# A change to a kernel

A Trainium2 kernel in Tile. Each change is traced through the code before it is run; then its result is given, and at the end why.

## The inputs

From the reference program:

~~~python
kernel_name = 'mk_adaln_ffn_d1_seqx_r4_cd39a7'
~~~

The reference program's inputs, by name, type and shape:

~~~text
x: float32 [64, 64, 512]
itok_B_1_198: int32 [64]
L0_cond_weights: float32 [200, 64, 64]
L0_ffn_w_up: float32 [1024, 512]
L0_ffn_w_down: float32 [512, 1024]
~~~

## The kernel

This version passes the check below.

~~~python
from contextlib import ExitStack
import concourse.bass as bass
import concourse.tile as tile
from concourse import mybir
from concourse.masks import make_identity
from concourse._compat import with_exitstack
F32 = mybir.dt.float32
BF16 = mybir.dt.bfloat16
I32 = mybir.dt.int32
AF = mybir.ActivationFunctionType
ALU = mybir.AluOpType
AX = mybir.AxisListType
PSUM = bass.MemoryType.PSUM
F16 = mybir.dt.float16
P = 128
EPS = 1e-5
QB = 127.0
HALF = 1536.0
MAGIC = 12582912.0 + 0x6600
@with_exitstack
def adaln_ffn_kernel(
    ctx: ExitStack,
    tc: tile.TileContext,
    x: bass.AP,
    cond: bass.AP,
    cw: bass.AP,
    w_up: bass.AP,
    w_down: bass.AP,
    had: bass.AP,
    out: bass.AP,
):
    nc = tc.nc
    B, C, T = x.shape
    D = cw.shape[2]
    FF = w_up.shape[0]
    assert C == D == 64 and w_up.shape[1] == T
    NJ = T // P
    NF = FF // P
    NS = B * C // P
    SPG = 4
    TOK = SPG * P
    assert NJ == 4 and NF == 8 and NS % SPG == 0
    c1 = float(T) ** -0.5
    c2 = float(FF) ** -0.5
    xv = x.rearrange("(s b) c t -> s (b c) t", b=2)
    xcv = x.rearrange("(s b) c (a t) -> s (c a) b t", b=2, a=2)
    ov = out.rearrange("(s b) c t -> s (b c) t", b=2)
    cwv = cw.rearrange("s c d -> (s c) d")
    const = ctx.enter_context(tc.tile_pool(name="const", bufs=1))
    xcpool = ctx.enter_context(tc.tile_pool(name="xcpool", bufs=6))
    xrpool = ctx.enter_context(tc.tile_pool(name="xrpool", bufs=4))
    wpool = ctx.enter_context(tc.tile_pool(name="wpool", bufs=6))
    work = ctx.enter_context(tc.tile_pool(name="work", bufs=3))
    small = ctx.enter_context(tc.tile_pool(name="small", bufs=4))
    tokpool = ctx.enter_context(tc.tile_pool(name="tokpool", bufs=16))
    gpool = ctx.enter_context(tc.tile_pool(name="gpool", bufs=2))
    ps = ctx.enter_context(tc.tile_pool(name="ps", bufs=4, space=PSUM))
    pst = ctx.enter_context(tc.tile_pool(name="pst", bufs=2, space=PSUM))
    psz = ctx.enter_context(tc.tile_pool(name="psz", bufs=1, space=PSUM))
    hm = const.tile([P, P], F32, tag="hm")
    ident = const.tile([P, P], F16, tag="ident")
    ones = const.tile([P, P], F32, tag="ones")
    nc.vector.memset(ones, 1.0)
    cnd = const.tile([P, B], I32, tag="cnd")
    nc.sync.dma_start(cnd, cond.rearrange("(o n) -> o n", o=1).broadcast_to([P, B]))
    part_i = const.tile([P, 1], I32, tag="part_i")
    nc.gpsimd.iota(part_i, pattern=[[0, 1]], base=0, channel_multiplier=1)
    a_i = const.tile([P, 1], I32, tag="a_i")
    nc.vector.tensor_scalar(a_i, part_i, 1, None, ALU.bitwise_and)
    row_i = const.tile([P, 1], I32, tag="row_i")
    nc.vector.tensor_scalar(row_i, part_i, 1, None, ALU.logical_shift_right)
    row_f = const.tile([P, 1], F32, tag="row_f")
    nc.vector.tensor_copy(row_f, row_i)
    idx = const.tile([P, B], I32, tag="idx")
    nc.vector.tensor_scalar(idx, cnd, float(C), row_f, ALU.mult, ALU.add)
    sgn = const.tile([P, 1], F32, tag="sgn")
    nc.vector.tensor_scalar(sgn, a_i, -2.0, 1.0, ALU.mult, ALU.add)
    xc, xr, w2 = {}, {}, {}
    def load(s):
        xc[s] = xcpool.tile([P, 2, T // 2], F32, tag="xc", name=f"xc_{s}")
        nc.sync.dma_start(xc[s], xcv[s])
        w2[s] = wpool.tile([P, 2, P], F32, tag="w2", name=f"w2_{s}")
        for b in range(2):
            i = 2 * s + b
            nc.gpsimd.indirect_dma_start(
                out=w2[s][:, b, :D],
                out_offset=None,
                in_=cwv,
                in_offset=bass.IndirectOffsetOnAxis(ap=idx[:, i : i + 1], axis=0),
            )
    def load_residual(s):
        xr[s] = xrpool.tile([P, T], F32, tag="xr", name=f"xr_{s}")
        nc.sync.dma_start(xr[s], xv[s])
    wuT = const.tile([P, NJ, FF], BF16, tag="wuT")
    wdT = const.tile([P, NF, T], BF16, tag="wdT")
    CH = 4
    wraw = {}
    def load_weight(name, w):
        n, k = w.shape
        wraw[name] = gpool.tile([P, n // P, k], F32, tag="ga", name=f"raw_{name}")
        wv = w.rearrange("(a p) k -> p a k", p=P)
        na = n // P // CH
        for i in range(CH):
            sl = slice(i * na, (i + 1) * na)
            nc.sync.dma_start(wraw[name][:, sl], wv[:, sl])
    def weight_quant(name, wT):
        raw = wraw[name]
        na, k = raw.shape[1] // CH, raw.shape[2]
        part = small.tile([P, CH], F32, tag="part", name=f"part_{name}")
        for i in range(CH):
            nc.vector.tensor_reduce(
                part[:, i : i + 1],
                raw[:, i * na : (i + 1) * na].rearrange("p a k -> p (a k)"),
                AX.X,
                ALU.add,
                apply_absolute_value=True,
            )
        tot = ps.tile([P, 512], F32, tag="ps", name=f"tot_{name}")
        nc.tensor.matmul(tot[:, :CH], ones, part, start=True, stop=True)
        mean = small.tile([P, 1], F32, tag="mean", name=f"mean_{name}")
        nc.vector.tensor_reduce(mean, tot[:, :CH], AX.X, ALU.add)
        scale = const.tile([P, 1], F32, tag=f"scale_{name}", name=f"scale_{name}")
        nc.vector.tensor_scalar(scale, mean, 1.0 / (CH * na * P * k), EPS, ALU.mult, ALU.max)
        inv = small.tile([P, 1], F32, tag="inv", name=f"inv_{name}")
        nc.vector.reciprocal(inv, scale)
        for i in range(CH):
            sl = raw[:, i * na : (i + 1) * na]
            r = work.tile([P, na, k], F32, tag="wr", name=f"wr_{name}_{i}")
            nc.vector.tensor_scalar(r, sl, inv, MAGIC, ALU.mult, ALU.add)
            t = work.tile([P, na, k], F32, tag="wt", name=f"wt_{name}_{i}")
            nc.vector.tensor_scalar(t, r, MAGIC + 1.0, MAGIC - 1.0, ALU.min, ALU.max)
            tv = halves(t.rearrange("p a k -> p (a k)"))
            for a in range(na):
                pt = pst.tile([P, NF, P], F16, tag="pst", name=f"pt_{name}_{i}_{a}")
                for c in range(k // P):
                    o = a * k + c * P
                    nc.tensor.transpose(pt[:, c, :], tv[:, o : o + P], ident)
                f = i * na + a
                unhalf(wT[:, :, f * P : (f + 1) * P], pt[:, : k // P, :])
        return scale
    xb, yT, r1, qT = {}, {}, {}, {}
    tt, e2, kd = {}, {}, {}
    ga, g2, r2, q2T, osc = {}, {}, {}, {}, {}
    def halves(r):
        return r.bitcast(F16).rearrange("p (n h) -> p n h", h=2)[:, :, 0]
    def unhalf(dst, src):
        nc.scalar.activation(dst, src, AF.Copy, bias=-HALF)
    def butterfly(engine, dst, src):
        engine.tensor_tensor(dst[0], src[0], src[1], ALU.add)
        engine.tensor_tensor(dst[1], src[0], src[1], ALU.subtract)
    def prepare(s):
        xb[s] = work.tile([P, 2, 2, P], F32, tag="xb", name=f"xb_{s}")
        v = xc[s].rearrange("p b (j q) -> p b j q", j=2)
        butterfly(nc.gpsimd, [xb[s][:, :, i] for i in range(2)], [v[:, :, i] for i in range(2)])
        nc.gpsimd.tensor_scalar(w2[s][:, :, D:], w2[s][:, :, :D], sgn, 1.0, ALU.mult, ALU.mult)
    def condition(s):
        py = ps.tile([P, 2, 2, 2, D], F32, tag="ps", name=f"py_{s}")
        for b in range(2):
            for j in range(2):
                nc.tensor.matmul(
                    py[:, b, j].rearrange("p a d -> p (a d)"),
                    xb[s][:, b, j, :],
                    w2[s][:, b, :],
                    start=True,
                    stop=True,
                )
        yT[s] = work.tile([P, 4, 2, D], F32, tag="yT", name=f"yT_{s}")
        nc.scalar.copy(
            yT[s].rearrange("p c b d -> p b c d"), py.rearrange("p b j a d -> p b (j a) d")
        )
    def quantize(pz, n, qs, name):
        r = work.tile([P, n], F32, tag=f"r{n}", name=f"r_{name}")
        nc.scalar.activation(r, pz, AF.Copy, bias=MAGIC, scale=qs)
        return r
    def transform1(s):
        pz = ps.tile([P, T], F32, tag="ps", name=f"pz_{s}")
        for c in range(NJ):
            a, j = divmod(c, 2)
            nc.tensor.matmul(
                pz[:, c * P : (c + 1) * P],
                yT[s][:, j * 2 + a].rearrange("p b d -> p (b d)"),
                hm,
                start=True,
                stop=True,
            )
        am = small.tile([P, 1], F32, tag="am1", name=f"am1_{s}")
        nc.vector.tensor_reduce(am, pz, AX.X, ALU.max, apply_absolute_value=True)
        tt[s] = small.tile([P, 1], F32, tag="tt", name=f"tt_{s}")
        nc.vector.tensor_scalar(tt[s], am, 1.0 / QB, EPS / (QB * c1), ALU.mult, ALU.max)
        qs = small.tile([P, 1], F32, tag="qs1", name=f"qs1_{s}")
        nc.vector.reciprocal(qs, tt[s])
        r1[s] = quantize(pz, T, qs, f"1_{s}")
        e2[s] = tokpool.tile([P, 1], F32, tag="e2", name=f"e2_{s}")
        nc.gpsimd.tensor_scalar(e2[s], qs, qs, ke, ALU.mult, ALU.mult)
        kd[s] = tokpool.tile([P, 1], F32, tag="kd", name=f"kd_{s}")
        nc.gpsimd.tensor_scalar(kd[s], tt[s], tt[s], kc, ALU.mult, ALU.mult)
    def transpose1(s):
        g, p = divmod(s, SPG)
        if p == 0:
            qT[g] = gpool.tile([P, NJ, TOK], BF16, tag="qT", name=f"qT_{g}")
        pt = pst.tile([P, NF, P], F16, tag="pst", name=f"pt1_{s}")
        rv = halves(r1[s])
        for j in range(NJ):
            nc.tensor.transpose(pt[:, j, :], rv[:, j * P : (j + 1) * P], ident)
        unhalf(qT[g][:, :, p * P : (p + 1) * P], pt[:, :NJ, :])
    gf = {}
    def up(g, f):
        ph = ps.tile([P, TOK], F32, tag="ps", name=f"ph_{g}_{f}")
        for j in range(NJ):
            nc.tensor.matmul(
                ph, wuT[:, j, f * P : (f + 1) * P], qT[g][:, j, :], start=(j == 0), stop=(j == NJ - 1)
            )
        nc.scalar.activation(ph, ph, AF.Relu)
        gf[f] = work.tile([P, TOK], F32, tag="gf", bufs=4, name=f"gf_{g}_{f}")
        nc.scalar.activation(gf[f], ph, AF.Square)
    def mix_pair(g, f):
        if f == 0:
            ga[g] = gpool.tile([P, NF, TOK], F32, tag="ga", name=f"ga_{g}")
        h = NF // 2
        butterfly(nc.vector, [ga[g][:, f], ga[g][:, f + h]], [gf[f], gf[f + h]])
    def mix(s):
        g, p = divmod(s, SPG)
        v = ga[g][:, :, p * P : (p + 1) * P].rearrange("p (a b c) q -> p a b c q", a=2, b=2)
        gb = work.tile([P, NF, P], F32, tag="gb", name=f"gb_{s}")
        vb = gb.rearrange("p (a b c) q -> p a b c q", a=2, b=2)
        butterfly(nc.vector, [vb[:, :, i] for i in range(2)], [v[:, :, i] for i in range(2)])
        g2[s] = work.tile([P, NF, P], F32, tag="g2", name=f"g2_{s}")
        vb = gb.rearrange("p (a c) q -> p a c q", c=2)
        v2 = g2[s].rearrange("p (a c) q -> p a c q", c=2)
        butterfly(nc.vector, [v2[:, :, i] for i in range(2)], [vb[:, :, i] for i in range(2)])
    def transform2(s):
        pz = psz.tile([P, NF, P], F32, tag="psz", name=f"pz2_{s}")
        for f in range(NF):
            nc.tensor.matmul(pz[:, f, :], g2[s][:, f, :], hm, start=True, stop=True)
        pz = pz.rearrange("p f q -> p (f q)")
        am = small.tile([P, 1], F32, tag="am2", name=f"am2_{s}")
        nc.vector.tensor_reduce(am, pz, AX.X, ALU.max, apply_absolute_value=True)
        t2 = small.tile([P, 1], F32, tag="t2", name=f"t2_{s}")
        nc.vector.tensor_scalar(t2, am, 1.0 / QB, e2[s], ALU.mult, ALU.max)
        qs = small.tile([P, 1], F32, tag="qs2", name=f"qs2_{s}")
        nc.vector.reciprocal(qs, t2)
        r2[s] = quantize(pz, FF, qs, f"2_{s}")
        osc[s] = small.tile([P, 1], F32, tag="osc", name=f"osc_{s}")
        nc.gpsimd.tensor_scalar(osc[s], t2, kd[s], sd, ALU.mult, ALU.mult)
    def transpose2(s):
        pt = pst.tile([P, NF, P], F16, tag="pst", name=f"pt2_{s}")
        rv = halves(r2[s])
        for f in range(NF):
            nc.tensor.transpose(pt[:, f, :], rv[:, f * P : (f + 1) * P], ident)
        q2T[s] = work.tile([P, NF, P], BF16, tag="q2T", name=f"q2T_{s}")
        unhalf(q2T[s], pt)
    def down(s):
        po = ps.tile([P, T], F32, tag="ps", name=f"po_{s}")
        for f in range(NF):
            nc.tensor.matmul(po, q2T[s][:, f, :], wdT[:, f, :], start=(f == 0), stop=(f == NF - 1))
        ot = work.tile([P, T], F32, tag="ot", name=f"ot_{s}")
        nc.vector.scalar_tensor_tensor(ot, po, osc[s], xr[s], ALU.mult, ALU.add)
        nc.sync.dma_start(ov[s], ot)
    HEAD = SPG
    LOADS = 4
    load(0)
    nc.sync.dma_start(hm, had)
    make_identity(nc, ident)
    load(1)
    load_weight("up", w_up)
    for s in range(2, HEAD + LOADS):
        load(s)
    load_weight("down", w_down)
    su = weight_quant("up", wuT)
    ku = const.tile([P, 1], F32, tag="ku")
    nc.vector.tensor_scalar(ku, su, c1 * c2**0.5, None, ALU.mult)
    kc = const.tile([P, 1], F32, tag="kc")
    nc.vector.tensor_scalar(kc, ku, ku, None, ALU.mult)
    ke = const.tile([P, 1], F32, tag="ke")
    nc.vector.reciprocal(ke, kc)
    nc.vector.tensor_scalar(ke, ke, EPS / QB, None, ALU.mult)
    for s in range(HEAD):
        prepare(s)
        condition(s)
        transform1(s)
        transpose1(s)
    prepare(HEAD)
    condition(HEAD)
    sd = weight_quant("down", wdT)
    def valid(s):
        return 0 <= s < NS
    for k in range(NS + SPG + 3):
        g, p = divmod(k, SPG)
        ld, ah, mx, tr, dn = k + HEAD + LOADS, k + HEAD, k - SPG, k - SPG - 1, k - SPG - 2
        if valid(ld):
            load(ld)
        if valid(mx):
            load_residual(mx)
        if valid(tr):
            transform2(tr)
        if valid(ah):
            transform1(ah)
        if valid(ah + 1):
            prepare(ah + 1)
        if valid(k):
            up(g, p)
        if valid(dn):
            down(dn)
        if valid(tr):
            transpose2(tr)
        if valid(ah):
            transpose1(ah)
        if valid(ah + 1):
            condition(ah + 1)
        if valid(k):
            up(g, p + NF // 2)
            mix_pair(g, p)
        if valid(mx):
            mix(mx)
_INS = ["x", "itok_B_1_198", "L0_cond_weights", "L0_ffn_w_up", "L0_ffn_w_down"]
def kernel(**inputs):
    import numpy as np
    import concourse.bacc as bacc
    from concourse.bass_utils import run_bass_kernel_spmd
    had = np.ones((1, 1), np.float32)
    while had.shape[0] < P:
        had = np.block([[had, had], [had, -had]])
    nc = bacc.Bacc("TRN2", target_bir_lowering=False, num_devices=1)
    arrays = {f"in_{n}": np.ascontiguousarray(inputs[n]) for n in _INS}
    arrays["had"] = np.ascontiguousarray(had)
    args = [
        nc.dram_tensor(n, a.shape, mybir.dt.from_np(a.dtype), kind="ExternalInput").ap()
        for n, a in arrays.items()
    ]
    x = arrays["in_x"]
    args.append(nc.dram_tensor("out", x.shape, mybir.dt.from_np(x.dtype), kind="ExternalOutput").ap())
    with tile.TileContext(nc) as tc:
        adaln_ffn_kernel(tc, *args)
    r = run_bass_kernel_spmd(nc, [arrays], core_ids=[0])
    return r.results[0]["out"]
~~~

## The check

Each version is built for the chip and then run in the instruction-level simulator with its race detector on. The run must end, and the outputs must be finite and agree with the reference within bounds. A version can fail by a data race, a semaphore race, a deadlock, NaN or inf, wrong values, a read of memory that it has not written, or a refusal by the build. The simulator fills memory that was never written with NaN and refuses most reads of bytes that still belong to an earlier tile. Tile gives a tile its slot at its first write; tiles of one tag take their slots in the order in which the code first writes them, while other ready work may be reordered; a deadlock over slots is found when the kernel is built. The race detector takes semaphore waits and drains, with what follows from them, as order. Queue order serves between TensorE's matmuls and transposes, except in the row-tile case below; on another engine it does not order a compute instruction's write after an earlier compute instruction's read, whatever the distance. It also counts as data races, when nothing orders them, two engines on one PSUM bank and 32-partition quadrant, reads included; two matmuls from different row tiles of one tiling mode into one bank and quadrant; and two Pool instructions in which different Q7 cores both read or both write the same 16 partitions, the cores being counted from each operand's start partition. A wait on an engine's compute instruction covers its earlier compute instructions. Most reads of SBUF or PSUM bytes last written under another tensor's name are refused, padding included.

## Change 1, to the kernel above

~~~diff
--- before.py
+++ after.py
@@ -103,48 +103,56 @@
         for i in range(CH):
             sl = slice(i * na, (i + 1) * na)
             nc.sync.dma_start(wraw[name][:, sl], wv[:, sl])
-    def weight_quant(name, wT):
+    part, inv, wt = {}, {}, {}
+    def weight_sum(name, i):
         raw = wraw[name]
-        na, k = raw.shape[1] // CH, raw.shape[2]
-        part = small.tile([P, CH], F32, tag="part", name=f"part_{name}")
-        for i in range(CH):
-            nc.vector.tensor_reduce(
-                part[:, i : i + 1],
-                raw[:, i * na : (i + 1) * na].rearrange("p a k -> p (a k)"),
-                AX.X,
-                ALU.add,
-                apply_absolute_value=True,
-            )
+        na = raw.shape[1] // CH
+        if i == 0:
+            part[name] = small.tile([P, CH], F32, tag="part", name=f"part_{name}")
+        nc.vector.tensor_reduce(
+            part[name][:, i : i + 1],
+            raw[:, i * na : (i + 1) * na].rearrange("p a k -> p (a k)"),
+            AX.X,
+            ALU.add,
+            apply_absolute_value=True,
+        )
+    def weight_scale(name):
+        n = wraw[name].shape[1] * wraw[name].shape[2] * P
         tot = ps.tile([P, 512], F32, tag="ps", name=f"tot_{name}")
-        nc.tensor.matmul(tot[:, :CH], ones, part, start=True, stop=True)
+        nc.tensor.matmul(tot[:, :CH], ones, part[name], start=True, stop=True)
         mean = small.tile([P, 1], F32, tag="mean", name=f"mean_{name}")
         nc.vector.tensor_reduce(mean, tot[:, :CH], AX.X, ALU.add)
         scale = const.tile([P, 1], F32, tag=f"scale_{name}", name=f"scale_{name}")
-        nc.vector.tensor_scalar(scale, mean, 1.0 / (CH * na * P * k), EPS, ALU.mult, ALU.max)
-        inv = small.tile([P, 1], F32, tag="inv", name=f"inv_{name}")
-        nc.vector.reciprocal(inv, scale)
-        for i in range(CH):
-            sl = raw[:, i * na : (i + 1) * na]
-            r = work.tile([P, na, k], F32, tag="wr", name=f"wr_{name}_{i}")
-            nc.vector.tensor_scalar(r, sl, inv, MAGIC, ALU.mult, ALU.add)
-            t = work.tile([P, na, k], F32, tag="wt", name=f"wt_{name}_{i}")
-            nc.vector.tensor_scalar(t, r, MAGIC + 1.0, MAGIC - 1.0, ALU.min, ALU.max)
-            tv = halves(t.rearrange("p a k -> p (a k)"))
-            for a in range(na):
-                pt = pst.tile([P, NF, P], F16, tag="pst", name=f"pt_{name}_{i}_{a}")
-                for c in range(k // P):
-                    o = a * k + c * P
-                    nc.tensor.transpose(pt[:, c, :], tv[:, o : o + P], ident)
-                f = i * na + a
-                unhalf(wT[:, :, f * P : (f + 1) * P], pt[:, : k // P, :])
+        nc.vector.tensor_scalar(scale, mean, 1.0 / n, EPS, ALU.mult, ALU.max)
+        inv[name] = const.tile([P, 1], F32, tag=f"inv_{name}", name=f"inv_{name}")
+        nc.vector.reciprocal(inv[name], scale)
         return scale
-    xb, yT, r1, qT = {}, {}, {}, {}
-    tt, e2, kd = {}, {}, {}
-    ga, g2, r2, q2T, osc = {}, {}, {}, {}, {}
+    def weight_round(name, i):
+        raw = wraw[name]
+        na, k = raw.shape[1] // CH, raw.shape[2]
+        sl = raw[:, i * na : (i + 1) * na]
+        r = work.tile([P, na, k], F32, tag="wr", bufs=2, name=f"wr_{name}_{i}")
+        nc.vector.tensor_scalar(r, sl, inv[name], MAGIC, ALU.mult, ALU.add)
+        wt[name, i] = work.tile([P, na, k], F32, tag="wt", bufs=2, name=f"wt_{name}_{i}")
+        nc.vector.tensor_scalar(wt[name, i], r, MAGIC + 1.0, MAGIC - 1.0, ALU.min, ALU.max)
+    def weight_transpose(name, wT, i):
+        na, k = wraw[name].shape[1] // CH, wraw[name].shape[2]
+        tv = halves(wt[name, i].rearrange("p a k -> p (a k)"))
+        for a in range(na):
+            pt = pst.tile([P, NF, P], F16, tag="pst", name=f"pt_{name}_{i}_{a}")
+            for c in range(k // P):
+                o = a * k + c * P
+                nc.tensor.transpose(pt[:, c, :], tv[:, o : o + P], ident)
+            f = i * na + a
+            unhalf(wT[:, :, f * P : (f + 1) * P], pt[:, : k // P, :])
     def halves(r):
         return r.bitcast(F16).rearrange("p (n h) -> p n h", h=2)[:, :, 0]
     def unhalf(dst, src):
         nc.scalar.activation(dst, src, AF.Copy, bias=-HALF)
+    xb, py, yT, pz1, qs1, r1, pt1, qT = {}, {}, {}, {}, {}, {}, {}, {}
+    tt, e2, kd = {}, {}, {}
+    ph, gf, ga, gb, g2 = {}, {}, {}, {}, {}
+    pz2, qs2, t2, r2, pt2, q2T, osc, po = {}, {}, {}, {}, {}, {}, {}, {}
     def butterfly(engine, dst, src):
         engine.tensor_tensor(dst[0], src[0], src[1], ALU.add)
         engine.tensor_tensor(dst[1], src[0], src[1], ALU.subtract)
@@ -153,111 +161,129 @@
         v = xc[s].rearrange("p b (j q) -> p b j q", j=2)
         butterfly(nc.gpsimd, [xb[s][:, :, i] for i in range(2)], [v[:, :, i] for i in range(2)])
         nc.gpsimd.tensor_scalar(w2[s][:, :, D:], w2[s][:, :, :D], sgn, 1.0, ALU.mult, ALU.mult)
-    def condition(s):
-        py = ps.tile([P, 2, 2, 2, D], F32, tag="ps", name=f"py_{s}")
+    def cond_pe(s):
+        py[s] = ps.tile([P, 2, 2, 2, D], F32, tag="ps", name=f"py_{s}")
         for b in range(2):
             for j in range(2):
                 nc.tensor.matmul(
-                    py[:, b, j].rearrange("p a d -> p (a d)"),
+                    py[s][:, b, j].rearrange("p a d -> p (a d)"),
                     xb[s][:, b, j, :],
                     w2[s][:, b, :],
                     start=True,
                     stop=True,
                 )
+    def cond_act(s):
         yT[s] = work.tile([P, 4, 2, D], F32, tag="yT", name=f"yT_{s}")
         nc.scalar.copy(
-            yT[s].rearrange("p c b d -> p b c d"), py.rearrange("p b j a d -> p b (j a) d")
+            yT[s].rearrange("p c b d -> p b c d"), py[s].rearrange("p b j a d -> p b (j a) d")
         )
     def quantize(pz, n, qs, name):
         r = work.tile([P, n], F32, tag=f"r{n}", name=f"r_{name}")
         nc.scalar.activation(r, pz, AF.Copy, bias=MAGIC, scale=qs)
         return r
-    def transform1(s):
-        pz = ps.tile([P, T], F32, tag="ps", name=f"pz_{s}")
+    def h1_pe(s):
+        pz1[s] = ps.tile([P, T], F32, tag="ps", name=f"pz_{s}")
         for c in range(NJ):
             a, j = divmod(c, 2)
             nc.tensor.matmul(
-                pz[:, c * P : (c + 1) * P],
+                pz1[s][:, c * P : (c + 1) * P],
                 yT[s][:, j * 2 + a].rearrange("p b d -> p (b d)"),
                 hm,
                 start=True,
                 stop=True,
             )
+    def h1_dve(s):
         am = small.tile([P, 1], F32, tag="am1", name=f"am1_{s}")
-        nc.vector.tensor_reduce(am, pz, AX.X, ALU.max, apply_absolute_value=True)
+        nc.vector.tensor_reduce(am, pz1[s], AX.X, ALU.max, apply_absolute_value=True)
         tt[s] = small.tile([P, 1], F32, tag="tt", name=f"tt_{s}")
         nc.vector.tensor_scalar(tt[s], am, 1.0 / QB, EPS / (QB * c1), ALU.mult, ALU.max)
-        qs = small.tile([P, 1], F32, tag="qs1", name=f"qs1_{s}")
-        nc.vector.reciprocal(qs, tt[s])
-        r1[s] = quantize(pz, T, qs, f"1_{s}")
+        qs1[s] = small.tile([P, 1], F32, tag="qs1", name=f"qs1_{s}")
+        nc.vector.reciprocal(qs1[s], tt[s])
+    def h1_act(s):
+        r1[s] = quantize(pz1[s], T, qs1[s], f"1_{s}")
+    def h1_pool(s):
         e2[s] = tokpool.tile([P, 1], F32, tag="e2", name=f"e2_{s}")
-        nc.gpsimd.tensor_scalar(e2[s], qs, qs, ke, ALU.mult, ALU.mult)
+        nc.gpsimd.tensor_scalar(e2[s], qs1[s], qs1[s], ke, ALU.mult, ALU.mult)
         kd[s] = tokpool.tile([P, 1], F32, tag="kd", name=f"kd_{s}")
         nc.gpsimd.tensor_scalar(kd[s], tt[s], tt[s], kc, ALU.mult, ALU.mult)
-    def transpose1(s):
+    def t1_pe(s):
+        pt1[s] = pst.tile([P, NF, P], F16, tag="pst", name=f"pt1_{s}")
+        rv = halves(r1[s])
+        for j in range(NJ):
+            nc.tensor.transpose(pt1[s][:, j, :], rv[:, j * P : (j + 1) * P], ident)
+    def t1_act(s):
         g, p = divmod(s, SPG)
         if p == 0:
             qT[g] = gpool.tile([P, NJ, TOK], BF16, tag="qT", name=f"qT_{g}")
-        pt = pst.tile([P, NF, P], F16, tag="pst", name=f"pt1_{s}")
-        rv = halves(r1[s])
-        for j in range(NJ):
-            nc.tensor.transpose(pt[:, j, :], rv[:, j * P : (j + 1) * P], ident)
-        unhalf(qT[g][:, :, p * P : (p + 1) * P], pt[:, :NJ, :])
-    gf = {}
-    def up(g, f):
-        ph = ps.tile([P, TOK], F32, tag="ps", name=f"ph_{g}_{f}")
+        unhalf(qT[g][:, :, p * P : (p + 1) * P], pt1[s][:, :NJ, :])
+    def up_pe(g, f):
+        ph[f] = ps.tile([P, TOK], F32, tag="ps", name=f"ph_{g}_{f}")
         for j in range(NJ):
             nc.tensor.matmul(
-                ph, wuT[:, j, f * P : (f + 1) * P], qT[g][:, j, :], start=(j == 0), stop=(j == NJ - 1)
+                ph[f],
+                wuT[:, j, f * P : (f + 1) * P],
+                qT[g][:, j, :],
+                start=(j == 0),
+                stop=(j == NJ - 1),
             )
-        nc.scalar.activation(ph, ph, AF.Relu)
-        gf[f] = work.tile([P, TOK], F32, tag="gf", bufs=4, name=f"gf_{g}_{f}")
-        nc.scalar.activation(gf[f], ph, AF.Square)
-    def mix_pair(g, f):
+    def up_act(g, f):
+        nc.scalar.activation(ph[f], ph[f], AF.Relu)
+        gf[f] = work.tile([P, TOK], F32, tag="gf", bufs=6, name=f"gf_{g}_{f}")
+        nc.scalar.activation(gf[f], ph[f], AF.Square)
+    def mix_a(g, f):
         if f == 0:
             ga[g] = gpool.tile([P, NF, TOK], F32, tag="ga", name=f"ga_{g}")
         h = NF // 2
         butterfly(nc.vector, [ga[g][:, f], ga[g][:, f + h]], [gf[f], gf[f + h]])
-    def mix(s):
+    def mix_b(s):
         g, p = divmod(s, SPG)
         v = ga[g][:, :, p * P : (p + 1) * P].rearrange("p (a b c) q -> p a b c q", a=2, b=2)
-        gb = work.tile([P, NF, P], F32, tag="gb", name=f"gb_{s}")
-        vb = gb.rearrange("p (a b c) q -> p a b c q", a=2, b=2)
+        gb[s] = work.tile([P, NF, P], F32, tag="gb", name=f"gb_{s}")
+        vb = gb[s].rearrange("p (a b c) q -> p a b c q", a=2, b=2)
         butterfly(nc.vector, [vb[:, :, i] for i in range(2)], [v[:, :, i] for i in range(2)])
+    def mix_c(s):
         g2[s] = work.tile([P, NF, P], F32, tag="g2", name=f"g2_{s}")
-        vb = gb.rearrange("p (a c) q -> p a c q", c=2)
+        vb = gb[s].rearrange("p (a c) q -> p a c q", c=2)
         v2 = g2[s].rearrange("p (a c) q -> p a c q", c=2)
         butterfly(nc.vector, [v2[:, :, i] for i in range(2)], [vb[:, :, i] for i in range(2)])
-    def transform2(s):
-        pz = psz.tile([P, NF, P], F32, tag="psz", name=f"pz2_{s}")
+    def h2_pe(s):
+        pz2[s] = psz.tile([P, NF, P], F32, tag="psz", name=f"pz2_{s}")
         for f in range(NF):
-            nc.tensor.matmul(pz[:, f, :], g2[s][:, f, :], hm, start=True, stop=True)
-        pz = pz.rearrange("p f q -> p (f q)")
+            nc.tensor.matmul(pz2[s][:, f, :], g2[s][:, f, :], hm, start=True, stop=True)
+    def h2_dve(s):
         am = small.tile([P, 1], F32, tag="am2", name=f"am2_{s}")
-        nc.vector.tensor_reduce(am, pz, AX.X, ALU.max, apply_absolute_value=True)
-        t2 = small.tile([P, 1], F32, tag="t2", name=f"t2_{s}")
-        nc.vector.tensor_scalar(t2, am, 1.0 / QB, e2[s], ALU.mult, ALU.max)
-        qs = small.tile([P, 1], F32, tag="qs2", name=f"qs2_{s}")
-        nc.vector.reciprocal(qs, t2)
-        r2[s] = quantize(pz, FF, qs, f"2_{s}")
+        flat = pz2[s].rearrange("p f q -> p (f q)")
+        nc.vector.tensor_reduce(am, flat, AX.X, ALU.max, apply_absolute_value=True)
+        t2[s] = small.tile([P, 1], F32, tag="t2", name=f"t2_{s}")
+        nc.vector.tensor_scalar(t2[s], am, 1.0 / QB, e2[s], ALU.mult, ALU.max)
+        qs2[s] = small.tile([P, 1], F32, tag="qs2", name=f"qs2_{s}")
+        nc.vector.reciprocal(qs2[s], t2[s])
+    def h2_act(s):
+        r2[s] = quantize(pz2[s].rearrange("p f q -> p (f q)"), FF, qs2[s], f"2_{s}")
+    def h2_pool(s):
         osc[s] = small.tile([P, 1], F32, tag="osc", name=f"osc_{s}")
-        nc.gpsimd.tensor_scalar(osc[s], t2, kd[s], sd, ALU.mult, ALU.mult)
-    def transpose2(s):
-        pt = pst.tile([P, NF, P], F16, tag="pst", name=f"pt2_{s}")
+        nc.gpsimd.tensor_scalar(osc[s], t2[s], kd[s], sd[0], ALU.mult, ALU.mult)
+    def t2_pe(s):
+        pt2[s] = pst.tile([P, NF, P], F16, tag="pst", name=f"pt2_{s}")
         rv = halves(r2[s])
         for f in range(NF):
-            nc.tensor.transpose(pt[:, f, :], rv[:, f * P : (f + 1) * P], ident)
+            nc.tensor.transpose(pt2[s][:, f, :], rv[:, f * P : (f + 1) * P], ident)
+    def t2_act(s):
         q2T[s] = work.tile([P, NF, P], BF16, tag="q2T", name=f"q2T_{s}")
-        unhalf(q2T[s], pt)
-    def down(s):
-        po = ps.tile([P, T], F32, tag="ps", name=f"po_{s}")
+        unhalf(q2T[s], pt2[s])
+    def down_pe(s):
+        po[s] = ps.tile([P, T], F32, tag="ps", name=f"po_{s}")
         for f in range(NF):
-            nc.tensor.matmul(po, q2T[s][:, f, :], wdT[:, f, :], start=(f == 0), stop=(f == NF - 1))
+            nc.tensor.matmul(
+                po[s], q2T[s][:, f, :], wdT[:, f, :], start=(f == 0), stop=(f == NF - 1)
+            )
+    def down_dve(s):
         ot = work.tile([P, T], F32, tag="ot", name=f"ot_{s}")
-        nc.vector.scalar_tensor_tensor(ot, po, osc[s], xr[s], ALU.mult, ALU.add)
+        nc.vector.scalar_tensor_tensor(ot, po[s], osc[s], xr[s], ALU.mult, ALU.add)
         nc.sync.dma_start(ov[s], ot)
     HEAD = SPG
     LOADS = 4
+    sd = []
     load(0)
     nc.sync.dma_start(hm, had)
     make_identity(nc, ident)
@@ -266,7 +292,24 @@
     for s in range(2, HEAD + LOADS):
         load(s)
     load_weight("down", w_down)
-    su = weight_quant("up", wuT)
+    ctx.enter_context(tc.manual_schedule())
+    def head(s):
+        cond_pe(s)
+        cond_act(s)
+        h1_pe(s)
+        h1_dve(s)
+        h1_act(s)
+        t1_pe(s)
+        t1_act(s)
+        if s + 3 <= HEAD + 1:
+            prepare(s + 3)
+    for s in range(3):
+        prepare(s)
+    for i in range(CH - 1):
+        weight_sum("up", i)
+    head(0)
+    weight_sum("up", CH - 1)
+    su = weight_scale("up")
     ku = const.tile([P, 1], F32, tag="ku")
     nc.vector.tensor_scalar(ku, su, c1 * c2**0.5, None, ALU.mult)
     kc = const.tile([P, 1], F32, tag="kc")
@@ -274,44 +317,70 @@
     ke = const.tile([P, 1], F32, tag="ke")
     nc.vector.reciprocal(ke, kc)
     nc.vector.tensor_scalar(ke, ke, EPS / QB, None, ALU.mult)
+    for i in range(CH):
+        weight_round("up", i)
+        if i + 1 < HEAD:
+            head(i + 1)
+        weight_transpose("up", wuT, i)
     for s in range(HEAD):
-        prepare(s)
-        condition(s)
-        transform1(s)
-        transpose1(s)
-    prepare(HEAD)
-    condition(HEAD)
-    sd = weight_quant("down", wdT)
+        h1_pool(s)
+    cond_pe(HEAD)
+    cond_act(HEAD)
     def valid(s):
         return 0 <= s < NS
-    for k in range(NS + SPG + 3):
+    for k in range(NS + SPG + 4):
         g, p = divmod(k, SPG)
-        ld, ah, mx, tr, dn = k + HEAD + LOADS, k + HEAD, k - SPG, k - SPG - 1, k - SPG - 2
-        if valid(ld):
-            load(ld)
+        ah, mx, tr, dn = k + HEAD, k - SPG, k - SPG - 2, k - SPG - 3
+        if valid(k + HEAD + LOADS):
+            load(k + HEAD + LOADS)
+        if valid(tr):
+            load_residual(tr)
+            h2_pe(tr)
+            h2_dve(tr)
+            h2_pool(tr)
+        if valid(ah):
+            h1_pe(ah)
+            h1_dve(ah)
+            h1_pool(ah)
+        if valid(k):
+            up_pe(g, p)
+        if valid(ah + 2):
+            prepare(ah + 2)
+        if valid(tr):
+            h2_act(tr)
+        if valid(ah):
+            h1_act(ah)
+        if valid(k):
+            up_act(g, p)
+        if valid(k - 1):
+            mix_a(*divmod(k - 1, SPG))
+        if valid(dn):
+            down_pe(dn)
+            down_dve(dn)
+        if k < 2:
+            weight_sum("down", 2 * k)
+            weight_sum("down", 2 * k + 1)
+        if k == 1:
+            sd.append(weight_scale("down"))
+        if 2 <= k < 4:
+            for i in range(2 * k - 4, 2 * k - 2):
+                weight_round("down", i)
+                weight_transpose("down", wdT, i)
+        if valid(tr):
+            t2_pe(tr)
+            t2_act(tr)
+        if valid(ah):
+            t1_pe(ah)
+            t1_act(ah)
         if valid(mx):
-            load_residual(mx)
-        if valid(tr):
-            transform2(tr)
-        if valid(ah):
-            transform1(ah)
+            mix_b(mx)
+            mix_c(mx)
         if valid(ah + 1):
-            prepare(ah + 1)
+            cond_pe(ah + 1)
+            cond_act(ah + 1)
         if valid(k):
-            up(g, p)
-        if valid(dn):
-            down(dn)
-        if valid(tr):
-            transpose2(tr)
-        if valid(ah):
-            transpose1(ah)
-        if valid(ah + 1):
-            condition(ah + 1)
-        if valid(k):
-            up(g, p + NF // 2)
-            mix_pair(g, p)
-        if valid(mx):
-            mix(mx)
+            up_pe(g, p + NF // 2)
+            up_act(g, p + NF // 2)
 _INS = ["x", "itok_B_1_198", "L0_cond_weights", "L0_ffn_w_up", "L0_ffn_w_down"]
 def kernel(**inputs):
     import numpy as np
~~~

### Trace

1. The hunks, in order.
 - Weight quantization becomes `weight_sum`, `weight_scale`, `weight_round` and `weight_transpose`. `inv` moves to const, and `wr` and `wt` go from 3 to 2 slots.
 - Token stages are split per engine. PSUM tiles `py`, `pz1`, `pt1`, `ph`, `pz2`, `pt2` and `po` are now kept in dicts, and `gf` goes from 4 to 6 slots.
 - `sd` becomes a list.
 - `tc.manual_schedule()` is entered after the first loads, followed by a new head order.
 - The loop is re-staged: tr = k-6, dn = k-7, `mix_a` one trip late, `prepare` two ahead, down weights over k = 0..3, and the trip count is NS+8.

2. Weight arithmetic. `n = wraw[name].shape[1] * wraw[name].shape[2] * P` gives 8·512·128 for up and 4·1024·128 for down, equal to the old `CH * na * P * k`. All four columns of `part` are written (0..2 before `head(0)`, 3 after it) before the matmul against `ones`. For down, k=0 sums 0 and 1, k=1 sums 2 and 3, and `weight_scale("down")` follows. Rounding takes chunks 0,1 at k=2 and 2,3 at k=3. Each `inv` has its own const tag and is written before the rounds. The values match the old ones.

3. Does `wt` with two slots hold? `weight_round("up", i)` writes one, `head(i+1)` runs, and `weight_transpose` reads it before the next round. At most one is live. `wr` dies in the same call. `wr` and `wt` are 4 KiB per partition each for both weights, so dropping one slot each saves 8 KiB. Two more `gf` slots of 2 KiB add 4 KiB. Space falls.

4. Head, by hand. `prepare(0..2)` fills three `xb` slots. `head(0)` reads `xb[0]` in `cond_pe(0)` before `prepare(3)`. `head(1)` frees slot 1 before `prepare(4)`, `head(2)` frees slot 2 before `prepare(5)`, and `head(3)` prepares nothing (6 > 5). `cond_pe(4)` reads `xb[4]`. At k=0 `prepare(6)` needs the slot of `xb[3]`, read in `head(3)`. At k the live ones are k+5 and k+6. This closes.

5. Deferred Pool work: `h1_pool` runs only after all four heads. `tt` and `qs1` have 4 slots and four tiles each are live (0..3). The fifth, `tt[4]`, is written by `h1_dve(4)` at k=0, after `h1_pool(0)` in the code. This closes exactly at the bound. `ke` and `kc` are written before `h1_pool`.

6. PSUM. `ps` (4 banks), in trip k: `pz1[k+4]`, `ph[p]`, `po`, possibly `tot_down`, `py[k+5]`, `ph[p+4]`. `h1_dve` and `h1_act` read `pz1` and `up_act` reads `ph[p]` before `down_pe`; `po`, `tot`, `py` and the second `ph` are each consumed before the next allocation. At most two are live. `pst` (2 banks): each pe half is followed directly by its act half. `psz` (2 banks, one slot): `h2_pe`, `h2_dve` and `h2_act` of one s lie in one trip, and the next `h2_pe` comes a trip later. The total is 8 banks, unchanged. Readers of one bank on VectorE and ScalarE are separate instructions; Tile serializes same-bank pairs across engines within a tensor, so `h1_dve` and `h1_act` on `pz1` are ordered.

7. `gf` and dict keys. At k=4, `up_act(1,0)` rebinds `gf[0]`, then `mix_a(0,3)` reads `gf[3]` and `gf[7]`, which still belong to k=3. At k=1, `up_act(0,1)` precedes `mix_a(0,0)`, which reads `gf[0]` and `gf[4]`. No key needed is overwritten, and live tiles stay at or below four of six slots. The last pair is mixed at k=NS.

8. `ga` tag, 2 slots: `raw_up`, `raw_down`, `ga_0`, `ga_1`, ... `ga_0` is first written at k=1, after the last up round. `ga_1` is first written at k=5, while `raw_down` is last read at k=3. `ga_2` is at k=9, and `mix_b(3)`, the last reader of `ga_0`, is at k=7. `mix_b(0)` at k=4 needs `mix_a(0,0..3)`, done at k=1..4, the last earlier in the same trip. This closes.

9. `qT`: `qT[1]` is filled at k=0..3 by `t1_act(4..7)` and read from k=4. `qT[2]` is first written at k=4, after `up_pe(0,7)` at k=3. wuT is whole before k=0. wdT is whole at k=3, first read at k=7.

10. Late stages. `g2[s]` is written at k=s+4, read at k=s+6: at trip k, `h2_pe(k-6)` precedes `mix_c(k-4)`, leaving two live of 3. `q2T`, `osc` and `xr` live from k=s+6 to s+7 within 3, 4 and 4 slots. `e2` and `kd` hold about ten tiles of 16. `sd[0]` is first used at k=6 and appended at k=1. The last trip is k=NS+7; `down_dve(NS-1)` runs at NS+6, so every output is stored.

11. Loads in the loop: `load(k+8)` needs the `xc` slot of k+2 (prepared) and the `w2` slot of k+2 (`cond_pe(k+2)`, done). At k=0 both were in `head(2)`. This closes.

12. Loads before the loop: `load(6)` needs the slots of `xc[0]` and `w2[0]`, whose readers `prepare(0)` and `cond_pe(0)` come later in the code. The `w2[6]` gather is on the Pool queue, as is `prepare(0)`. If it were fixed ahead of `prepare(0)`, Pool would wait on `cond_pe(0)`, which needs `prepare(0)`'s writes: a deadlock. Is it fixed there? `for s in range(2, HEAD + LOADS)` is traced before `ctx.enter_context(tc.manual_schedule())`, so those loads fall outside the manual region and remain ready work that the scheduler may defer until a slot is free. The manual order then binds only the later instructions, and none of those before `cond_pe(0)` needs `xc[6]` or `w2[6]`. `xc[6]` is first needed by `prepare(6)` at k=0. `raw_down` has its own free slot. How the builder joins the two regions is not printed; the printed placement shows no cycle.

13. Inside the manual region, does code order itself make a cycle? Each write has its producer and its slot's last reader earlier in the code (steps 3 to 11), so code order is a valid order for all engines together.

14. Operands: `h1_pool` and `h2_pool` read only SBUF scalars, and the Pool engine never touches PSUM. `h2_act` reads `pz2` through a rearranged view, as before. The numerical chain is unchanged.

15. Weighing. No certain fault was found. The riskiest access is the gather into `w2[6]`, closed by its place ahead of `manual_schedule()`. `tt[4]` at the exact slot bound is closed by `h1_pool(s)` before the loop. A pass is forecast, with a slot deadlock at build as the leading alternative.

Verdict before the run: it passes the check (chance of passing: 77 in 100).

### Result

The version passed the check. It also gave the right result on a Trainium2 chip.

## Why change 1 passed

A near version deadlocked:

~~~text
DeadlockException: Deadlock detected!
Tile ga_1_824 (needed by I-825, InstTensorTensor from kernel.py::157) is waiting for a slot of tag 'ga' of pool 'gpool' (bufs=2); all of that tag's slots are held by ga_0_533, raw_down_190.
If the tiles on a line above must be live at the same time, raise bufs= for their tag or give some of them another tag.
  line 400, in kernel: with tile.TileContext(nc) as tc:
~~~

From that version to this one:

~~~diff
--- before.py
+++ after.py
@@ -358,10 +358,11 @@
             down_pe(dn)
             down_dve(dn)
-        if k < CH:
-            weight_sum("down", k)
-        if k == CH - 1:
+        if k < 2:
+            weight_sum("down", 2 * k)
+            weight_sum("down", 2 * k + 1)
+        if k == 1:
             sd.append(weight_scale("down"))
-        if CH <= k < CH + 2:
-            for i in range(2 * (k - CH), 2 * (k - CH) + 2):
+        if 2 <= k < 4:
+            for i in range(2 * k - 4, 2 * k - 2):
                 weight_round("down", i)
                 weight_transpose("down", wdT, i)
~~~

The `ga` tag of `gpool` has 2 slots for `raw_up`, `raw_down`, `ga_0`, `ga_1` and later tiles. After `ctx.enter_context(tc.manual_schedule())` the listed order appears to bind (inferred from the deadlock), so each first write needs its slot's last reader listed earlier when both are on the same engine, as `mix_a` and `weight_round` are here on VectorE.

`ga_0` is first written by `mix_a` at k=1, after the last up round. `ga_1` is first written at k=5 through `if valid(k - 1)`. `ga_0` is then still needed, since `mix_b(3)` reads it at k=7, so `raw_down` must be finished. `if 2 <= k < 4:` places its last `weight_round` at k=3, two trips early.

The near version summed one chunk per trip, scaled at k=3 and rounded chunks 0,1 at k=4 and 2,3 at k=5. Within trip 5 `mix_a` stands before `weight_round`, so the write of `ga_1` waited on reads listed after it. The message agrees: `ga_1_824`, needed by an `InstTensorTensor`, likely the first add of `butterfly`, waits while `ga_0_533` and `raw_down_190` hold both slots. The slot count comes from the code and the message; the near version built no program. The passing version also ran correctly on the chip.

The trace in hindsight. The forecast was right. Step 8 decided it: it set `ga_1` at k=5 against the last read of `raw_down` at k=3, and `ga_2` at k=9 against `mix_b(3)` at k=7.

Step 11 is false in "At k=0 both were in `head(2)`". Only `cond_pe(2)` is there; `prepare(2)` is in `for s in range(3): prepare(s)` before `head(0)`. The loads still close.

Step 12 rested on a guess about how loads traced before `manual_schedule()` are placed. The pass settles that they cause no deadlock. Step 15 ranked that gather riskiest, while the near run shows `ga` was a real risk.

To carry over. When work is moved across trips of a loop under a manual schedule, list every tile sharing a tag and check that each new tile's first write comes after the last read of the tile whose slot it needs, down to the order within one trip.
